# A change to a kernel

A Trainium2 kernel in raw Bass. Each change is traced through the code before it is run; then its result is given, and at the end why.

## The inputs

From the reference program:

~~~python
kernel_name = 'mk_xattn_ffn_d2_seqx_r8_b5cb1b'
~~~

The reference program's inputs, by name, type and shape:

~~~text
x: float32 [4, 512, 128]
ctx_1024: float32 [4, 77, 128]
mask_Bx1xSxS2_ik1: int32 [4, 1, 512, 77]
L0_xattn_W_q: float32 [128, 128]
L0_xattn_b_q: float32 [128]
L0_xattn_W_k: float32 [128, 128]
L0_xattn_b_k: float32 [128]
L0_xattn_W_v: float32 [128, 128]
L0_xattn_b_v: float32 [128]
L0_xattn_W_o: float32 [128, 128]
L0_xattn_b_o: float32 [128]
L0_ffn_ln1_g: float32 [128]
L0_ffn_ln1_b: float32 [128]
L0_ffn_ln2_g: float32 [128]
L0_ffn_ln2_b: float32 [128]
L0_ffn_wq: float32 [128, 128]
L0_ffn_bq: float32 [128]
L0_ffn_wk: float32 [128, 128]
L0_ffn_bk: float32 [128]
L0_ffn_wv: float32 [128, 128]
L0_ffn_bv: float32 [128]
L0_ffn_wo: float32 [128, 128]
L0_ffn_bo: float32 [128]
L0_ffn_gate_w: float32 [128, 8]
L0_ffn_gate_b: float32 [8]
L0_ffn_w1: float32 [8, 128, 512]
L0_ffn_b1: float32 [8, 512]
L0_ffn_w2: float32 [8, 512, 128]
L0_ffn_b2: float32 [8, 128]
L1_xattn_Wq: float32 [128, 128]
L1_xattn_bq: float32 [128]
L1_xattn_Wkv: float32 [128, 256]
L1_xattn_bkv: float32 [256]
L1_xattn_Wo: float32 [128, 128]
L1_xattn_bo: float32 [128]
L1_ffn_w_router: float32 [128]
L1_ffn_W1: float32 [128, 512]
L1_ffn_b1: float32 [512]
L1_ffn_W2: float32 [512, 128]
L1_ffn_b2: float32 [128]
~~~

## The kernel

This version passes the check below. Parts that the changes do not touch are left out, as marked.

~~~python
from contextlib import ExitStack
import concourse.bass as bass
from concourse import mybir
F32 = mybir.dt.float32
BF16 = mybir.dt.bfloat16
I32 = mybir.dt.int32
ALU = mybir.AluOpType
ACT = mybir.ActivationFunctionType
AX = mybir.AxisListType
B, S, D, SC = 4, 512, 128, 77
H = 16
DK = D // H
P = 128
NT = S // P
G, HG = 4, 4
NE, F = 8, 512
NF = F // P
TOPK = S // 2
EPS = 1e-5
PROD = 9 * DK
ALIBI = 6
CORNER = S - (S - SC) - 1
BIG = 2.0 ** 60
QSCALE = DK ** -0.5
MAXROW = P - 3
SCP = 96
W_NAMES = ["q0", "k0", "v0", "o0", "q1", "k1", "v1", "o1", "q2", "k2", "v2", "o2"]
C_NAMES = ["bq0", "bk0", "bq1", "bk1", "bq2", "bk2", "g1", "c1", "g2", "c2"]
R_NAMES = ["bv0", "bo0", "bv1", "bo1", "bv2", "bo2", "fb2", "router"]
RING = 3
NPROBS = [8, 4]
LEAD = 8
KINDS = {
    "load": (None, [("sp", 2.0)], []),
    "ctx": ("act_took", [("pe", 0.2), ("act", 0.3)], ["load"]),
    "mask": ("act_took", [("dve", 0.4), ("pe", 0.4), ("act", 0.5)], ["load"]),
    "z": ("act_took", [("pe", 0.9), ("act", 0.5)], ["norm"]),
    "q": ("act_took", [("pe", 1.0), ("act", 0.5)], ["z"]),
    "k": ("act_took", [("pe", 1.0), ("act", 0.5)], ["z"]),
    "rows": ("act_took", [("pe", 0.5), ("act", 0.5), ("dma", 2.5)], ["parts"]),
    "o": ("act_took", [("pe", 0.9), ("act", 0.5)], ["heads"]),
    "hot": ("act_took", [("pe", 0.5), ("act", 0.5)], ["logit"]),
    "ctxkv": ("dve_took", [("pe", 0.4), ("dve", 0.4)], ["ctx"]),
    "v": ("dve_took", [("pe", 0.9), ("dve", 0.9)], ["z"]),
    "heads": ("dve_took", [("pe", 0.9), ("dve", 0.5)], ["strips"]),
    "attn": ("dve_took", [("pe", 0.9), ("dve", 0.6)], ["o"]),
    "logit": ("dve_took", [("pe", 0.4), ("dve", 1.0)], ["z"]),
    "bias": ("dve_took", [("pe", 0.4), ("dve", 0.6)], ["hot"]),
    "rank": ("dve_took", [("pe", 0.9), ("dve", 6.0)], ["score"]),
    "max": ("max_taken", [("pe", 0.25), ("dve", 0.6)], ["split", "ctxsplit"]),
    "exp": ("probs", [("pe", 0.25), ("act", 0.48)], ["rows"]),
    "up": ("mid", [("pe", 0.9), ("act", 0.6)], ["z"]),
    "fup": ("mid", [("pe", 0.9), ("act", 0.6)], ["z"]),
    "split": (None, [("dve", 2.2), ("dma", 8.0)], ["q", "k"]),
    "ctxsplit": (None, [("dve", 0.8), ("dma", 8.0)], ["ctxkv"]),
    "parts": (None, [("dve", 0.6)], ["max"]),
    "pv": (None, [("pe", 0.8)], ["exp"]),
    "strips": (None, [("act", 0.5)], ["pv"]),
    "stats": (None, [("dve", 1.9), ("pool", 1.0)], ["attn", "acc", "load", "norm"]),
    "norm": (None, [("dve", 0.9)], ["stats"]),
    "residual": (None, [("pool", 1.0)], []),
    "base": (None, [("dve", 0.6)], []),
    "down": (None, [("pe", 0.9)], ["up", "fup"]),
    "acc": (None, [("dve", 1.0)], ["down"]),
    "score": (None, [("dve", 2.0), ("act", 1.5)], ["norm"]),
    "sum": (None, [("dve", 1.2)], ["down", "score"]),
    "out": (None, [("dve", 1.1)], ["sum"]),
}
USES_RING = {k for k, kind in KINDS.items() if kind[0]}
class Step:
    def __init__(self, st, kind, a=0, x=0):
        self.st, self.kind, self.a, self.x = st, kind, a, x
        self.n, self.bank, self.freed = 0, None, None
def attention_steps(st, a):
    steps, groups = [], G
    per = HG * NT if a == 1 else NT
    exps = HG * NT if a == 1 else HG
    emitted = 0
    def add(kind, x=0):
        steps.append(Step(st, kind, a, x))
    def take(n):
        nonlocal emitted
        for _ in range(n):
            if emitted < groups * per:
                add("max", emitted)
            emitted += 1
            if a == 1:
                if emitted % per == 0 and emitted <= groups * per:
                    add("parts", emitted // per - 1)
                if emitted % per == 3 and per < emitted < (groups + 1) * per:
                    add("rows", emitted // per - 1)
    if a == 1:
        take(per + LEAD)
    else:
        take(groups * per)
        add("parts")
        add("rows")
    total = groups * exps
    for e in range(total + 12):
        if e < total:
            add("exp", e)
            if a == 1:
                take(1)
        if e >= 5 and (e - 5) % HG == 0 and (e - 5) // HG < total // HG:
            k = (e - 5) // HG
            add("pv", k)
            if (k + 1) % (exps // HG) == 0:
                add("strips", (k + 1) // (exps // HG) - 1)
        if e >= exps + 4 and (e - exps - 4) % exps == 3 and (e - exps - 4) // exps < groups:
            add("heads", (e - exps - 4) // exps)
    have = {s.x for s in steps if s.kind == "heads"}
    for g in range(groups):
        if g not in have:
            add("heads", g)
    add("o")
    add("attn")
    return steps
def stream_steps(st):
    steps = []
    def add(kind, a=0, x=0):
        steps.append(Step(st, kind, a, x))
    if st == 0:
        add("load")
        add("ctx")
        add("mask")
        add("ctxkv")
        add("stats", 0)
        add("ctxsplit")
        add("norm", 0)
        add("residual", 0)
        add("z", 0)
        add("q", 0)
        add("split", 0, 0)
        steps += attention_steps(0, 0)
        add("stats", 1)
        add("norm", 1)
        add("stats", 2)
        add("residual", 1)
        add("norm", 2)
        add("z", 1)
        add("q", 1)
        add("k", 1)
        add("v", 1)
        add("split", 1, 0)
        add("split", 1, 1)
        steps += attention_steps(0, 1)
    else:
        add("load")
        add("stats", 0)
        add("base")
        add("norm", 0)
        add("z", 0)
        add("ctx")
        add("logit")
        add("up", 0, (0, 0))
        add("up", 0, (0, 1))
        add("hot")
        add("ctxkv")
        add("bias")
        add("ctxsplit")
        tiles = [(e, f) for e in range(NE) for f in range(NF)]
        for n, (e, f) in enumerate(tiles):
            if n + 2 < len(tiles):
                add("up", 0, tiles[n + 2])
            add("down", 0, (e, f))
            if f == NF - 1:
                add("acc", 0, e)
        add("stats", 1)
        add("residual", 2)
        add("norm", 1)
        add("z", 2)
        add("q", 2)
        add("split", 2, 0)
        steps += attention_steps(1, 2)
        add("stats", 2)
        add("norm", 2)
        add("z", 3)
        add("score")
        add("fup", 0, 0)
        add("fup", 0, 1)
        add("rank")
        for f in range(NF):
            if f + 2 < NF:
                add("fup", 0, f + 2)
            add("down", 1, (0, f))
        add("sum")
        add("out")
    seen = {}
    for s in steps:
        key = KINDS[s.kind][0] or s.kind
        s.n = seen.get(key, 0)
        seen[key] = s.n + 1
    ring = [s for s in steps if s.kind in USES_RING]
    for u, s in enumerate(ring):
        s.bank = u % RING
        if u >= RING:
            before = ring[u - RING]
            s.freed = (KINDS[before.kind][0], before.n + 1)
        else:
            before = [b for v, b in enumerate(ring) if v % RING == s.bank][-1]
            s.freed = (KINDS[before.kind][0], 0)
    return steps, seen
STEPS, TOTAL = zip(*[stream_steps(st) for st in range(2)])
def merged():
    free = {}
    done = [{}, {}]
    bank_free = [{}, {}]
    at, order = [0, 0], []
    starts = {}
    def start(q):
        ready = [done[q.st].get(k, 0.0) for k in KINDS[q.kind][2]]
        if q.kind == "exp" and q.a == 1:
            ready = [starts.get(("rows", q.x // (HG * NT)), 0.0)]
        if q.bank is not None:
            ready.append(bank_free[q.st].get(q.bank, 0.0))
        engine = KINDS[q.kind][1][0][0]
        return max([free.get(engine, 0.0)] + ready)
    while any(at[st] < len(STEPS[st]) for st in range(2)):
        ways = [(start(STEPS[st][at[st]]), at[st] / len(STEPS[st]), st) for st in range(2) if at[st] < len(STEPS[st])]
        when, _, st = min(ways)
        q = STEPS[st][at[st]]
        at[st] += 1
        order.append(q)
        for engine, us in KINDS[q.kind][1]:
            when = when if engine == "dma" else max(when, free.get(engine, 0.0))
            when += us
            if engine != "dma":
                free[engine] = when
        done[st][q.kind] = when
        if q.kind == "rows" and q.a == 1:
            starts["rows", q.x] = when
        if q.bank is not None:
            bank_free[st][q.bank] = when
    return order
def find(st, kind, a=None, x=None):
    return next(s for s in STEPS[st] if s.kind == kind and a in (None, s.a) and x in (None, s.x))
def build(nc, t):
    ctx = ExitStack()
    def sb(name, shape, dt=F32):
        return ctx.enter_context(nc.sbuf_tensor(name, shape, dt))
    def bank(name):
        return ctx.enter_context(nc.psum_tensor(name, [P, 512], F32))
    def sem(name):
        return ctx.enter_context(nc.semaphore(name))
    with ctx:
        w_sb = sb("w_sb", [P, len(W_NAMES), D])
        W = {n: w_sb[:, k, :] for k, n in enumerate(W_NAMES)}
        c_sb = sb("c_sb", [P, len(C_NAMES)])
        C = {n: c_sb[:, k:k + 1] for k, n in enumerate(C_NAMES)}
        qbias = sb("qbias", [P, 3])
        r_sb = sb("r_sb", [P, len(R_NAMES), D])
        R = {n: r_sb[:, k, :] for k, n in enumerate(R_NAMES)}
        gate_w = sb("gate_w", [P, NE])
        gate_b = sb("gate_b", [P, NE])
        w1 = sb("w1", [P, NE, F])
        b1 = sb("b1", [P, NE, NF])
        w2 = sb("w2", [P, NE, NF, D])
        b2 = sb("b2", [NE, D])
        fw1 = sb("fw1", [P, F])
        fb1 = sb("fb1", [P, NF])
        fw2 = sb("fw2", [P, NF, D])
        ident = sb("ident", [P, P])
        identb = sb("identb", [P, P], BF16)
        eye4 = sb("eye4", [SC, HG, SC], BF16)
        lower = sb("lower", [P, P])
        falling = sb("falling", [P, NE])
        halfneg = sb("halfneg", [P, NT])
        slopes = sb("slopes", [SC, 3, H, SC], BF16)
        corner = sb("corner", [SC, P], BF16)
        x0 = sb("x0", [P, NT, D])
        x1 = sb("x1", [P, NT, D])
        u1 = sb("u1", [P, NT, D])
        y = sb("y", [P, NT, D])
        x2 = sb("x2", [P, NT, D])
        x3 = sb("x3", [P, NT, D])
        mask_in = sb("mask_in", [P, NT, SC], I32)
        mask_neg = sb("mask_neg", [P, NT, SC], BF16)
        maskT = sb("maskT", [SCP, S], BF16)
        logit = sb("logit", [P, NT, NE])
        top = sb("top", [P, NT])
        hot = sb("hot", [P, NT, NE])
        pick = sb("pick", [P, NT, NE])
        hotT = sb("hotT", [NE, S])
        score = sb("score", [P, NT])
        junk = sb("junk", [P, S])
        counts = sb("counts", [P, NT, 3])
        rank = sb("rank", [P, NT])
        esig = sb("esig", [P, NT])
        weight = sb("weight", [P, NT])
        kp = sb("kp", [P, 3, S], BF16)
        qst01 = sb("qst01", [P, H, S], BF16)
        qst = [qst01, qst01, sb("qst2", [P, H, S], BF16)]
        kst = [sb("kst0", [P, H, SCP], BF16), sb("kst1", [P, H, S], BF16), sb("kst2", [P, H, SCP], BF16)]
        vx = [sb("vx0", [SCP, 1, H, 32]), sb("vx1", [P, NT, H, 32]), sb("vx2", [SCP, 1, H, 32])]
        class Stream:
            def __init__(self, st):
                def own(name, shape, dt=F32):
                    return sb(f"{name}_{st}", shape, dt)
                self.z = own("z", [P, NT, D])
                self.zT = own("zT", [P, S])
                self.res = own("res", [P, NT, D])
                self.stats = own("stats", [P, NT, 6])
                self.meanvar = own("meanvar", [P, NT, 2])
                self.vareps = own("vareps", [P, NT])
                self.rstd = own("rstd", [P, NT])
                self.lin = own("lin", [P, S])
                self.rest = own("rest", [P, S])
                self.qp = own("qp", [P, 3, S], BF16)
                self.ctx_in = own("ctx_in", [SC, D])
                self.ctxT = own("ctxT", [P, SC])
                self.kc = own("kc", [P, SC])
                self.kcr = own("kcr", [P, SC])
                self.kcp = own("kcp", [P, 3, SC], BF16)
                self.negmax = own("negmax", [P, NT, H])
                self.negrest = own("negrest", [P, NT, H])
                self.negp = own("negp", [P, NT, 3, H], BF16)
                self.mT = own("mT", [3 * H, S], BF16)
                self.probs = own("probs", [P, NPROBS[st], S])
                self.strips = self.lin
                self.rden = own("rden", [P, NT, HG])
                self.ring = [bank(f"ring{st}_{k}") for k in range(RING)]
                self.acc = bank(f"acc{st}")
        streams = [Stream(0), Stream(1)]
        mid = streams[1].probs
        counted = {
            "sync": "x_loaded ctx_loaded mask_loaded kctx_filled q_filled k_filled rows_filled stored",
            "tensor": "for_act for_dve max_scores scores for_mid pv_done down_done",
            "scalar": "act_took probs mid strips_ready sig_ready",
            "vector": "dve_took max_taken mask_num var_ready z_ready split_done kctx_parts kctx_lin max_parts "
                      "base_ready acc_done score_ready weight_ready summed out_ready",
            "gpsimd": "rstd_ready res_ready",
        }
        batch_counts = [{
            "x_loaded": 16 * (1 - st), "ctx_loaded": 16, "mask_loaded": 16 * (1 - st), "kctx_filled": 16 * 9,
            "stored": 16 * st, "q_filled": 16 * 9 * (2 - st), "k_filled": 16 * 9 * (1 - st),
            "rows_filled": 16 * sum(q.kind == "rows" for q in STEPS[st]),
            "for_act": TOTAL[st]["act_took"], "for_dve": TOTAL[st]["dve_took"], "max_scores": TOTAL[st]["max_taken"],
            "scores": TOTAL[st]["probs"], "for_mid": TOTAL[st].get("mid", 0), "pv_done": TOTAL[st]["pv"],
            "down_done": TOTAL[st].get("down", 0), "strips_ready": G * (2 - st), "sig_ready": st,
            "mask_num": 1 - st, "var_ready": 3, "z_ready": 3, "split_done": TOTAL[st]["split"], "kctx_parts": 1,
            "kctx_lin": 1, "max_parts": TOTAL[st]["parts"], "base_ready": st, "acc_done": NE * st,
            "score_ready": st, "weight_ready": st, "summed": st, "out_ready": st,
            "rstd_ready": 3, "res_ready": TOTAL[st]["residual"],
            "act_took": TOTAL[st]["act_took"], "dve_took": TOTAL[st]["dve_took"], "max_taken": TOTAL[st]["max_taken"],
            "probs": TOTAL[st]["probs"], "mid": TOTAL[st].get("mid", 0),
        } for st in range(2)]
        signals = [{n: sem(f"{n}_{st}") for names in counted.values() for n in names.split()} for st in range(2)]
        sig0, sig1 = signals
        per_batch = {signals[st][n]: count for st in range(2) for n, count in batch_counts[st].items()}
        consts, consts2, ones, ones1, cleared, cleared1, padded, pool_chain, qbias_ready, dma_order = (
            sem(n) for n in ("consts", "consts2", "ones", "ones1", "cleared", "cleared1", "padded", "pool_chain",
                             "qbias_ready", "dma_order"))
        chains = [sem(f"dve_chain{k}") for k in range(3)]
        def start_at_one(eng, name):
            for st in range(2):
                for n in counted[name].split():
                    eng.sem_inc(signals[st][n], 1)
        def counter(eng):
            def at(semaphore, b, count):
                per = per_batch[semaphore]
                if isinstance(b, int):
                    return per * b + (1 + count)
                value = eng.alloc_register()
                eng.reg_add(value, eng.to_reg(per * b), 1 + count)
                return value
            return at
        def run(eng, body):
            for q in STEPS[0]:
                body(0, q, 0)
            with eng.Fori(0, B - 1) as j:
                for q in merged():
                    body(j + 1 if q.st == 0 else j, q, 1)
            for q in STEPS[1]:
                body(B - 1, q, 2)
        N_CONST, N_CONST2 = 7, 16
        block = ctx.enter_context(nc.Block())
        @block.sync
        def _(sp):
            start_at_one(sp, "sync")
            def constants():
                for dst, name in [(ident, "ident"), (halfneg, "halfneg"), (c_sb, "c"), (w_sb, "w"),
                                  (identb, "identb"), (eye4, "eye4")]:
                    sp.dma_start(dst[:], t[name]).then_inc(consts, 16)
                sp.dma_start(r_sb[:], t["r"].partition_broadcast(P)).then_inc(consts, 16)
                sp.wait_ge(cleared, 3)
                sp.dma_start(kst[0][MAXROW:P, :, 0:SC], t["kones"][:, :, 0:SC]).then_inc(ones, 16)
            def constants_of_later_steps():
                sp.wait_ge(cleared1, 3)
                sp.dma_start(kst[1][MAXROW:P], t["kones"]).then_inc(ones1, 16)
                sp.dma_start(kst[2][PROD:PROD + ALIBI, :, 0:SC], t["kalibi"]).then_inc(consts2, 16)
                sp.dma_start(kst[2][MAXROW:P, :, 0:SC], t["kones"][:, :, 0:SC]).then_inc(consts2, 16)
                sp.dma_start(qst[2][PROD:PROD + ALIBI], t["qalibi"]).then_inc(consts2, 16)
                sp.dma_start(gate_b[:], t["gate_b"].partition_broadcast(P)).then_inc(consts2, 16)
                for dst, name in [(slopes, "slopes"), (corner, "corner"), (fb1, "fb1"), (b1, "b1"), (b2, "b2"),
                                  (gate_w, "gate_w"), (lower, "lower"), (falling, "falling"), (w1, "w1"), (w2, "w2"),
                                  (fw1, "fw1"), (fw2, "fw2")]:
                    sp.dma_start(dst[:], t[name]).then_inc(consts2, 16)
            def spread(dst, parts, width, filled, is_query):
                for i3 in range(3):
                    for j3 in range(3):
                        row = (i3 * 3 + j3) * DK
                        to = dst[row:row + DK, :, 0:width]
                        sp.dma_start(to.rearrange("d h t -> d (h t)") if width == S else to,
                                     parts[:, i3 if is_query else j3, :]).then_inc(filled, 16)
            at = counter(sp)
            def body(b, q, section):
                st, v, sig = q.st, streams[q.st], signals[q.st]
                if q.kind == "load":
                    took = at(sig["for_act"], b, 0)
                    if st == 0:
                        masked, added = at(sig["mask_num"], b, 0), at(sig["res_ready"], b, 0)
                        sp.wait_ge(sig["mask_num"], masked)
                        sp.wait_ge(sig["res_ready"], added)
                    sp.wait_ge(sig["for_act"], took)
                    sp.sem_inc(dma_order, 1)
                    if st == 0:
                        sp.dma_start(x0[:], t["x"][bass.ds(b, 1)].rearrange("o (t p) d -> p (o t) d", p=P))\
                            .then_inc(sig0["x_loaded"], 16)
                    sp.dma_start(v.ctx_in[:], t["ctx"][bass.ds(b, 1)].rearrange("o k d -> (o k) d"))\
                        .then_inc(sig["ctx_loaded"], 16)
                    if st == 0:
                        sp.dma_start(mask_in[:], t["mask"][bass.ds(b, 1)].rearrange("o e (t p) k -> p (o e t) k", p=P))\
                            .then_inc(sig0["mask_loaded"], 16)
                    if section == 0:
                        constants()
                elif q.kind == "ctxsplit":
                    sp.wait_ge(sig["kctx_parts"], at(sig["kctx_parts"], b, 1))
                    spread(kst[2 * st], v.kcp, SC, sig["kctx_filled"], False)
                elif q.kind == "split":
# ... lines 430 to 432 left out
                    else:
                        spread(kst[1], kp, S, sig["k_filled"], False)
                elif q.kind == "rows":
                    nh, h0 = (HG, q.x * HG) if q.a == 1 else (H, 0)
                    sp.wait_ge(sig["act_took"], at(sig["act_took"], b, q.n + 1))
                    sp.dma_start(qst[q.a][MAXROW:P, h0:h0 + nh].rearrange("p h t -> p (h t)"),
                                 v.mT[0:3 * nh, :]).then_inc(sig["rows_filled"], 16)
                    if section == 0 and q.a == 0:
                        constants_of_later_steps()
                elif q.kind == "out":
# ... lines 443 to 449 left out
        def _(pool):
# ... lines 451 to 458 left out
            def body(b, q, section):
# ... lines 460 to 464 left out
                elif q.kind == "residual":
# ... lines 466 to 475 left out
                    nc.gpsimd.tensor_tensor(v.res[:], x[:], R[f"bo{q.a}"].unsqueeze(1).to_broadcast([P, NT, D]),
                                            ALU.add)\
                        .then_inc(sig["res_ready"], 1)
                    if section == 0 and q.a == 0:
                        pool.wait_ge(sig0["res_ready"], 1 + 1)
                        for k, clear in enumerate((kst[1][P // 2:P], kst[2][:], qst[2][P // 2:P])):
                            if k:
                                pool.wait_ge(cleared1, k)
# ... lines 484 to 487 left out
        def _(act):
# ... lines 489 to 493 left out
            def body(b, q, _):
                st, v, sig = q.st, streams[q.st], signals[q.st]
                if KINDS[q.kind][0] == "act_took":
                    src = v.ring[q.bank]
                    src_b = src[:, 0:256].bitcast(BF16)
# ... lines 499 to 501 left out
                    elif q.kind == "mask":
                        ins = nc.scalar.activation(maskT[0:SC], src_b[0:SC, :], ACT.Copy)
                    elif q.kind == "z" and (st, q.a) in ((0, 1), (1, 0)):
                        g, c = ("g1", "c1") if st == 0 else ("g2", "c2")
                        ins = nc.scalar.activation(v.zT[:], src[:], ACT.Identity, bias=C[c], scale=C[g])
                    elif q.kind in ("z", "o"):
                        ins = nc.scalar.activation(v.zT[:], src[:], ACT.Copy)
                    elif q.kind in ("q", "k"):
# ... lines 510 to 513 left out
                        else:
                            ins = nc.scalar.activation(v.lin[:], src[:], ACT.Identity, bias=C["bk1"])
                    elif q.kind == "rows":
                        nh = HG if q.a == 1 else H
                        rows = find(st, "parts", q.a, q.x).n
                        act.wait_ge(sig["rows_filled"], at(sig["rows_filled"], b, 16 * rows))
                        ins = nc.scalar.activation(v.mT[0:3 * nh, :], src_b[0:3 * nh, :], ACT.Copy)
                    elif q.kind == "hot":
                        ins = nc.scalar.activation(hotT[:], src[0:NE, :], ACT.Copy)
                    ins.then_inc(sig["act_took"], 1)
                elif q.kind == "exp":
                    rows = P if q.a == 1 else SCP
                    act.wait_ge(sig["scores"], at(sig["scores"], b, q.n + 1))
                    act.wait_ge(sig["pv_done"], at(sig["pv_done"], b, max(q.n - NPROBS[st] + HG, 0) // HG))
                    nc.scalar.activation(v.probs[0:rows, q.n % NPROBS[st]], v.ring[q.bank][0:rows, :], ACT.Exp)\
                        .then_inc(sig["probs"], 1)
                elif q.kind == "strips":
                    groups = G * (q.a if st == 0 else 0) + q.x
                    last = find(st, "pv", q.a, (q.x + 1) * (NT if q.a == 1 else 1) - 1)
                    act.wait_ge(sig["pv_done"], at(sig["pv_done"], b, last.n + 1))
                    before = [s for s in STEPS[st] if s.kind == "heads"]
                    act.wait_ge(sig["for_dve"], at(sig["for_dve"], b, before[groups - 1].n + 1 if groups else 0))
                    nc.scalar.activation(v.strips[:], v.acc[:], ACT.Copy).then_inc(sig["strips_ready"], 1)
                elif q.kind == "up":
                    act.wait_ge(sig["for_mid"], at(sig["for_mid"], b, q.n + 1))
                    act.wait_ge(sig1["down_done"], at(sig1["down_done"], b, max(q.n - NF + 1, 0)))
                    e, f = q.x
                    nc.scalar.activation(mid[:, f], v.ring[q.bank][:], ACT.Relu, bias=b1[:, e, f:f + 1])\
                        .then_inc(sig["mid"], 1)
                elif q.kind == "fup":
                    act.wait_ge(sig["for_mid"], at(sig["for_mid"], b, q.n + 1))
                    nc.scalar.activation(mid[:, q.x], v.ring[q.bank][:], ACT.Gelu_apprx_tanh, bias=fb1[:, q.x:q.x + 1])\
# ... lines 546 to 551 left out
        def _(pe):
# ... lines 553 to 557 left out
            def transposes(dst, src, eye):
                for k in range(NT):
                    ins = nc.tensor.transpose(dst[:, k * P:(k + 1) * P], src(k), eye)
                return ins
            at = counter(pe)
            def body(b, q, section):
                st, v, sig = q.st, streams[q.st], signals[q.st]
                if st == 1 and not waited[0]:
                    waited[0] = True
                    pe.wait_ge(consts2, 16 * N_CONST2)
# ... lines 568 to 580 left out
                elif q.kind == "mask":
                    pe.wait_ge(sig0["mask_num"], at(sig0["mask_num"], b, 1))
                    transposes(dst_b[0:SC], lambda k: mask_neg[:, k, :], identb[:]).then_inc(sig["for_act"], 1)
                elif q.kind == "z":
                    norm = [[0, 2], [0, None, 1, 2]][st][a]
                    pe.wait_ge(sig["z_ready"], at(sig["z_ready"], b, norm + 1))
                    transposes(dst, lambda k: v.z[:, k, :], ident[:]).then_inc(sig["for_act"], 1)
                elif q.kind in ("q", "k"):
                    pe.wait_ge(sig["act_took"], at(sig["act_took"], b, find(st, "z", a).n + 1))
                    nc.tensor.matmul(dst[:], W[f"{q.kind}{a}"], v.zT[:], start=True, stop=True)\
                        .then_inc(sig["for_act"], 1)
                elif q.kind == "v":
# ... lines 593 to 595 left out
                    ins.then_inc(sig["for_dve"], 1)
                elif q.kind == "max":
                    if section == 0 and x == 0:
                        pe.wait_ge([ones, ones1][a], 16)
                    if x == 0:
# ... lines 601 to 607 left out
                    else:
# ... lines 609 to 621 left out
                        for c in range(HG):
                            h = g * HG + c
                            ins = nc.tensor.matmul(dst[:, c * SC:(c + 1) * SC], qst[a][0:MAXROW, h, k * P:(k + 1) * P],
                                                   kst[a][0:MAXROW, h, 0:SC], start=first and c == 0, stop=True,
                                                   skip_group_check=True)
                    ins.then_inc(sig["max_scores"], 1)
                elif q.kind == "rows":
                    nh = HG if a == 1 else H
                    pe.wait_ge(sig["max_parts"], at(sig["max_parts"], b, find(st, "parts", a, x).n + 1))
                    for k in range(NT):
                        cols = v.negp[:, k].rearrange("p a h -> p (a h)")
                        for r0 in range(0, 3 * nh, 32):
                            r1 = min(3 * nh, r0 + 32)
                            ins = nc.tensor.transpose(dst_b[r0:r1, k * P:(k + 1) * P], cols[:, r0:r1], identb[:])
                    ins.then_inc(sig["for_act"], 1)
                elif q.kind == "exp":
                    if a == 1:
                        g, k, c = x // (HG * NT), x % (HG * NT) // HG, x % HG
# ... lines 640 to 657 left out
                    ins.then_inc(sig["scores"], 1)
                elif q.kind == "pv":
                    pe.wait_ge(sig["probs"], at(sig["probs"], b, HG * (q.n + 1)))
                    g, k = divmod(x, NT) if a == 1 else (x, 0)
# ... lines 662 to 669 left out
                    for c in range(HG):
                        ins = nc.tensor.matmul(v.acc[32 * c:32 * c + 32, :], vx[a][:, k, g * HG + c, :],
                                               v.probs[0:m, (HG * q.n + c) % NPROBS[st], :], start=k == 0,
                                               stop=(k == NT - 1 or a != 1))
                    ins.then_inc(sig["pv_done"], 1)
                elif q.kind == "heads":
                    pe.wait_ge(sig["strips_ready"], at(sig["strips_ready"], b, G * (a if st == 0 else 0) + x + 1))
                    transposes(dst, lambda k: v.strips[:, k * P:(k + 1) * P], ident[:])\
                        .then_inc(sig["for_dve"], 1)
                elif q.kind == "o":
                    pe.wait_ge(sig["dve_took"], at(sig["dve_took"], b, find(st, "heads", a, G - 1).n + 1))
                    transposes(dst, lambda k: v.z[:, k, :], ident[:]).then_inc(sig["for_act"], 1)
                elif q.kind == "attn":
                    pe.wait_ge(sig["act_took"], at(sig["act_took"], b, find(st, "o", a).n + 1))
# ... lines 684 to 693 left out
                elif q.kind == "hot":
                    pe.wait_ge(sig1["dve_took"], at(sig1["dve_took"], b, find(1, "logit").n + 1))
                    transposes(dst[0:NE], lambda k: hot[:, k, :], ident[:]).then_inc(sig1["for_act"], 1)
                elif q.kind == "bias":
                    pe.wait_ge(sig1["act_took"], at(sig1["act_took"], b, find(1, "hot").n + 1))
# ... lines 699 to 701 left out
                    ins.then_inc(sig1["for_dve"], 1)
                elif q.kind in ("up", "fup"):
                    if q.kind == "up":
                        e, f = x
                        weights = w1[:, e, f * P:(f + 1) * P]
# ... lines 707 to 710 left out
                    nc.tensor.matmul(dst[:], weights, v.zT[:], start=True, stop=True).then_inc(sig1["for_mid"], 1)
                elif q.kind == "down":
                    e, f = x
                    pe.wait_ge(sig1["mid"], at(sig1["mid"], b, q.n + 1))
                    if f == 0:
                        if a == 0 and e == 0:
                            pe.wait_ge(sig1["summed"], at(sig1["summed"], b, 0))
                        elif a == 0:
# ... lines 719 to 722 left out
                    for k in range(NT):
                        ins = nc.tensor.matmul(v.acc[:, k * P:(k + 1) * P], mid[:, f, k * P:(k + 1) * P], weights,
                                               start=(f == 0 and k == 0), stop=(f == NF - 1), skip_group_check=True)
                    ins.then_inc(sig1["down_done"], 1)
                elif q.kind == "rank":
                    pe.wait_ge(sig1["score_ready"], at(sig1["score_ready"], b, 1))
                    transposes(dst, lambda k: score[:, k:k + 1].to_broadcast([P, P]), ident[:])\
                        .then_inc(sig1["for_dve"], 1)
            run(pe, body)
        @block.vector
        def _(dve):
# ... lines 734 to 745 left out
            LINKS = 91
            at = counter(dve)
            def body(b, q, section):
                st, v, sig = q.st, streams[q.st], signals[q.st]
                if st == 1 and not waited[0]:
                    waited[0] = True
                    dve.wait_ge(consts2, 16 * N_CONST2)
                def link(ins):
                    links[section] += 1
                    ins.then_inc(chains[section], 1)
                    turn = (b - 1 if st == 0 else b) if section == 1 else 0
                    dve.wait_ge(chains[section], LINKS * turn + links[section])
                def split(parts, src, rest):
                    link(nc.vector.tensor_copy(parts(0), src))
                    link(nc.vector.tensor_tensor(rest, src, parts(0), ALU.subtract))
                    link(nc.vector.tensor_copy(parts(1), rest))
                    return nc.vector.tensor_tensor(parts(2), rest, parts(1), ALU.subtract)
                a, x = q.a, q.x
                src = v.ring[q.bank] if q.bank is not None else None
                if KINDS[q.kind][0] == "dve_took":
                    dve.wait_ge(sig["for_dve"], at(sig["for_dve"], b, q.n + 1))
                if q.kind == "mask":
# ... lines 768 to 779 left out
                elif q.kind == "ctxsplit":
                    dve.wait_ge(sig["kctx_lin"], at(sig["kctx_lin"], b, 1))
                    dve.wait_ge(sig["kctx_filled"], at(sig["kctx_filled"], b, 0))
                    split(lambda p3: v.kcp[:, p3], v.kc[:], v.kcr[:]).then_inc(sig["kctx_parts"], 1)
                elif q.kind == "stats":
                    xin = [[x0, x1, u1], [y, x2, x3]][st][a]
# ... lines 786 to 813 left out
                elif q.kind == "split":
# ... lines 815 to 820 left out
                    parts = v.qp if x == 0 else kp
                    split(lambda p3: parts[:, p3, :], v.lin[:], v.rest[:]).then_inc(sig["split_done"], 1)
                elif q.kind == "v":
                    for k in range(NT):
# ... lines 825 to 827 left out
                    ins.then_inc(sig["dve_took"], 1)
                elif q.kind == "max":
                    dve.wait_ge(sig["max_scores"], at(sig["max_scores"], b, q.n + 1))
                    if a == 1:
                        h, k = divmod(x, NT)
                        if x % (HG * NT) == 0:
                            dve.wait_ge(sig["max_parts"], at(sig["max_parts"], b, find(st, "parts", 1, h // HG).n))
                        nc.vector.tensor_reduce(v.negmax[:, k, h % HG:h % HG + 1], src[:], AX.X, ALU.max,
                                                negate=True).then_inc(sig["max_taken"], 1)
                    else:
# ... lines 838 to 840 left out
                        nc.vector.tensor_reduce(v.negmax[:, k, g * HG:(g + 1) * HG],
                                                src[:, 0:HG * SC].rearrange("p (h k) -> p h k", k=SC),
                                                AX.X, ALU.max, negate=True).then_inc(sig["max_taken"], 1)
                elif q.kind == "parts":
                    nh = HG if a == 1 else H
                    last = find(st, "max", a, (HG * NT * (x + 1) if a == 1 else G * NT) - 1)
                    dve.wait_ge(sig["max_taken"], at(sig["max_taken"], b, last.n + 1))
                    before = [s for s in STEPS[st] if s.kind == "rows"]
                    dve.wait_ge(sig["for_act"], at(sig["for_act"], b, before[q.n - 1].n + 1 if q.n else 0))
                    parts = v.negp[:].rearrange("p k a h -> p k (a h)")[:, :, 0:3 * nh]\
                        .rearrange("p k (a h) -> p k a h", a=3)
                    split(lambda p3: parts[:, :, p3, :], v.negmax[:, :, 0:nh], v.negrest[:, :, 0:nh])\
                        .then_inc(sig["max_parts"], 1)
                elif q.kind == "heads":
                    dve.wait_ge(sig["dve_took"], at(sig["dve_took"], b, q.n))
                    view = src[:].rearrange("p (t c j) -> p t c j", t=NT, j=32)
# ... lines 857 to 861 left out
                elif q.kind == "attn":
                    dve.wait_ge(sig["res_ready"], at(sig["res_ready"], b, find(st, "residual", a).n + 1))
                    dst = [x1, y, x3][a]
                    if st == 0 and section:
                        dve.wait_ge(sig1["base_ready"], at(sig1["base_ready"], b - 1, 1))
                        dve.wait_ge(sig1["z_ready"], at(sig1["z_ready"], b - 1, 1))
# ... lines 868 to 874 left out
                elif q.kind == "logit":
                    link(nc.vector.tensor_tensor(logit[:], src[:, 0:NT * NE].rearrange("p (t e) -> p t e", e=NE),
                                                 gate_b[:].unsqueeze(1).to_broadcast([P, NT, NE]), ALU.add))
                    link(nc.vector.tensor_reduce(top[:], logit[:], AX.X, ALU.max))
                    link(nc.vector.tensor_tensor(pick[:], logit[:], top[:].unsqueeze(2).to_broadcast([P, NT, NE]),
                                                 ALU.is_equal))
                    link(nc.vector.tensor_tensor(pick[:], pick[:],
                                                 falling[:].unsqueeze(1).to_broadcast([P, NT, NE]), ALU.mult))
                    link(nc.vector.tensor_reduce(top[:], pick[:], AX.X, ALU.max))
                    nc.vector.tensor_tensor(hot[:], falling[:].unsqueeze(1).to_broadcast([P, NT, NE]),
                                            top[:].unsqueeze(2).to_broadcast([P, NT, NE]), ALU.is_equal)\
                        .then_inc(sig1["dve_took"], 1)
                elif q.kind == "bias":
                    dve.wait_ge(sig1["base_ready"], at(sig1["base_ready"], b, 1))
                    nc.vector.tensor_tensor(x2[:], x2[:], src[:].rearrange("p (t d) -> p t d", d=D), ALU.add)\
                        .then_inc(sig1["dve_took"], 1)
                elif q.kind == "acc":
                    dve.wait_ge(sig1["down_done"], at(sig1["down_done"], b, NF * (x + 1)))
                    if x:
# ... lines 894 to 896 left out
                    for k in range(NT):
                        ins = nc.vector.scalar_tensor_tensor(
                            out=x2[:, k, :], in0=v.acc[:, k * P:(k + 1) * P], scalar=hot[:, k, x:x + 1],
                            in1=x2[:, k, :], op0=ALU.mult, op1=ALU.add)
                    ins.then_inc(sig1["acc_done"], 1)
# ... lines 902 to 923 left out
                elif q.kind == "sum":
# ... lines 925 to 933 left out
                    nc.vector.tensor_tensor(junk[:].rearrange("p (t d) -> p t d", d=D),
                                            v.acc[:].rearrange("p (t d) -> p t d", d=D),
                                            R["fb2"].unsqueeze(1).to_broadcast([P, NT, D]), ALU.add)\
                        .then_inc(sig1["summed"], 1)
# ... lines 938 to 947 left out
def shape_constants():
    import numpy as np
    bf = np.dtype("bfloat16")
    def parts(a):
        out, rest = [], a.astype(np.float32)
        for _ in range(3):
            p = rest.astype(bf)
            out.append(p)
            rest = rest - p.astype(np.float32)
        return out
    slope = np.array([2.0 ** (-8.0 * (h + 1) / H) for h in range(H)], np.float32)
    eye = np.eye(SC, dtype=np.float32)
# ... lines 960 to 964 left out
    return {
# ... lines 966 to 972 left out
        "falling": np.tile(np.arange(NE, 0, -1).astype(np.float32), (P, 1)),
# ... lines 974 to 978 left out
def kernel(**inputs):
# ... lines 980 to 1007 left out
    tensors = {k: nc.dram_tensor(f"in_{k}", v.shape, mybir.dt.from_np(v.dtype), kind="ExternalInput").ap()
               for k, v in arrays.items()}
    tensors["out"] = nc.dram_tensor("out_dram", (B, S, D), F32, kind="ExternalOutput").ap()
    build(nc, tensors)
    result = run_bass_kernel_spmd(nc, [{f"in_{k}": v for k, v in arrays.items()}], core_ids=[0])
    return result.results[0]["out_dram"]
~~~

## The check

Each version is built for the chip and then run in the instruction-level simulator with its race detector on. The run must end, and the outputs must be finite and agree with the reference within bounds. A version can fail by a data race, a semaphore race, a deadlock, NaN or inf, wrong values, a read of memory that it has not written, or a refusal by the build. The simulator fills memory that was never written with NaN and refuses most reads of bytes that still belong to an earlier tile. The race detector takes semaphore waits and drains, with what follows from them, as order. Queue order serves between TensorE's matmuls and transposes, except in the row-tile case below; on another engine it does not order a compute instruction's write after an earlier compute instruction's read, whatever the distance. It also counts as data races, when nothing orders them, two engines on one PSUM bank and 32-partition quadrant, reads included; two matmuls from different row tiles of one tiling mode into one bank and quadrant; and two Pool instructions in which different Q7 cores both read or both write the same 16 partitions, the cores being counted from each operand's start partition. A wait on an engine's compute instruction covers its earlier compute instructions. Most reads of SBUF or PSUM bytes last written under another tensor's name are refused, padding included.

## Change 1, to the kernel above

~~~diff
--- before.py
+++ after.py
@@ -66,6 +66,8 @@
     "sum": (None, [("dve", 1.2)], ["down", "score"]),
     "out": (None, [("dve", 1.1)], ["sum"]),
 }
+HOP = 0.1
+BIAS = [30.0, 30.0]
 USES_RING = {k for k, kind in KINDS.items() if kind[0]}
 class Step:
     def __init__(self, st, kind, a=0, x=0):
@@ -205,30 +207,33 @@
     free = {}
     done = [{}, {}]
     bank_free = [{}, {}]
-    at, order = [0, 0], []
-    starts = {}
+    taken, order = [0, 0], []
     def start(q):
-        ready = [done[q.st].get(k, 0.0) for k in KINDS[q.kind][2]]
-        if q.kind == "exp" and q.a == 1:
-            ready = [starts.get(("rows", q.x // (HG * NT)), 0.0)]
+        seen = done[q.st]
+        ready = [seen[k][-1] for k in KINDS[q.kind][2] if k in seen]
+        if q.kind == "exp":
+            ready = [seen["rows"][-1 if q.a != 1 else (0 if q.st else 1) + q.x // (HG * NT)]]
+        elif q.kind == "pv":
+            ready = [seen["exp"][HG * (q.n + 1) - 1]]
+        elif q.kind == "down":
+            ready = [(seen["up"] + seen.get("fup", []))[q.n]]
+            if q.x[1] == 0 and q.x[0]:
+                ready.append(seen["acc"][q.x[0] - 1])
         if q.bank is not None:
             ready.append(bank_free[q.st].get(q.bank, 0.0))
-        engine = KINDS[q.kind][1][0][0]
-        return max([free.get(engine, 0.0)] + ready)
-    while any(at[st] < len(STEPS[st]) for st in range(2)):
-        ways = [(start(STEPS[st][at[st]]), at[st] / len(STEPS[st]), st) for st in range(2) if at[st] < len(STEPS[st])]
-        when, _, st = min(ways)
-        q = STEPS[st][at[st]]
-        at[st] += 1
+        return max([free.get(KINDS[q.kind][1][0][0], 0.0)] + [r + HOP for r in ready])
+    while any(taken[st] < len(STEPS[st]) for st in range(2)):
+        ways = [(start(q), BIAS[st] * taken[st] / len(STEPS[st]), st, q) for st in range(2)
+                for q in STEPS[st][taken[st]:taken[st] + 1]]
+        when, _, st, q = min(ways, key=lambda way: (way[0] + way[1], way[2]))
+        taken[st] += 1
         order.append(q)
-        for engine, us in KINDS[q.kind][1]:
-            when = when if engine == "dma" else max(when, free.get(engine, 0.0))
+        for k, (engine, us) in enumerate(KINDS[q.kind][1]):
+            when = when if engine == "dma" else max(when + HOP * (k > 0), free.get(engine, 0.0))
             when += us
             if engine != "dma":
                 free[engine] = when
-        done[st][q.kind] = when
-        if q.kind == "rows" and q.a == 1:
-            starts["rows", q.x] = when
+        done[st].setdefault(q.kind, []).append(when)
         if q.bank is not None:
             bank_free[st][q.bank] = when
     return order
~~~

### Trace

1. The hunks, in order.
 - Hunk 1 adds the module constants `HOP = 0.1` and `BIAS = [30.0, 30.0]`. No buffer or semaphore.
 - Hunk 2, first part: `at`/`starts` in `merged()` become `taken`, and `done[st][kind]` becomes a list of finish times.
 - Hunk 2, `start(q)`: new index expressions for `exp`, `pv`, `down`; each ready time gains `HOP`.
 - Hunk 2, selection: the key is now start time plus 30 times progress, ties by stream.
 - Hunk 2, engine times: a step's later engines start `HOP` later.
 - No instruction, operand, bank, semaphore count or shape is edited. Only the interleaving of the two streams in the `nc`-traced `Fori` body can change.

2. Names. `BIAS` and `HOP` are read only inside `merged()`. The step kind is the string `"bias"`, and `BIG` is a separate name. `STEPS` and `TOTAL` do not depend on them, so `q.n`, `q.bank` and `q.freed` stay as before. No printed line of `merged()` still uses `at` or `starts`.

3. Can `seen["rows"][...]` go out of range? For stream 0, a=0: `take(16)`, `parts`, `rows`, then the exps, so index -1 exists. For a=1 the index is 1 + x//16, with list entry 0 being the a=0 rows. `take(24)` adds rows 0 when `emitted` is 19, before exp 0. After exp e, `emitted` is 25+e, so rows 1 comes at 35 (e=10), rows 2 at 51 (e=26), rows 3 at 67 (e=42). They are first needed at e=16, 32 and 48. The last trip, e=63, reads index 1+3=4 of a five-entry list. Stream 1 runs only a=2 and reads -1 after its own rows. In range.

4. Can `seen["exp"][HG * (q.n + 1) - 1]` go out of range? For a=0, pv 0 is added after exp 5 and needs index 3; pv 3 comes at e=17 and needs 15, with 16 exps present. For a=1, pv 4 needs index 19, the fourth exp of a=1, and comes after its sixth. A middle one, n=11, needs 47, and k=7 is added at e=33, when 16+34=50 exist. The last, n=19, needs 79 of 80. `done` appends each step's time before the next of that stream is considered, so the lists match the step order. In stream 1, n=0..3 follow the a=0 pattern.

5. The `down` index: `(seen["up"] + seen.get("fup", []))[q.n]`. Two `up` steps precede the loop and `up` n+2 is added before `down` n, so entry n exists for n=0..31. `down` 32 is f=0 of a=1; by then 32 ups and at least three fups exist. `down` 35 needs fup 3, added at f=1. For f=0 and e>0 `seen["acc"][e - 1]` was added right after `down (e-1, 3)`. With a=1 `q.x[0]` is 0, so that branch is skipped. Every `down` has a tuple `q.x`. No exception arises.

6. Selection. `ways` holds the next step of each stream through a slice of at most one item. The key `(way[0] + way[1], way[2])` differs in the stream number, so `Step` objects are never compared. `taken[st] += 1` advances one stream by one, so each stream's own order survives and every step appears once. The computation is deterministic, so all engines that call `run` obtain the same order.

7. Deadlock: does a step now wait on one later in the merged order? Waits within a stream point to earlier steps of that stream or to an earlier batch, and that order is kept. The printed cross-stream waits are those of `attn` in stream 0: `dve.wait_ge(sig1["base_ready"], at(sig1["base_ready"], b - 1, 1))` and the same for `z_ready`. With b = j+1 they need `base` and `norm 0` of stream 1 in the same loop iteration j, earlier on the vector queue. This is the one order that the new key could break.

8. Trace of the key. Stream 0 has 11+48+11+162=232 steps, stream 1 has 152. First, both loads start at 0 and the tie takes stream 0; sp is then free at 2.0. Next, stream 0's `ctx` has key 2.1+30/232=2.23 and stream 1's `load` 2.0+0, so load 1 is second and ends at 4.0. Stream 1's `stats` can start from 4.1 with key about 4.3, then `base` and `norm` are entries 2 and 3, with progress terms of at most 0.6.

9. Stream 0's first `attn` is entry 58, with a progress term of 30*58/232=7.5. Before it come `ctxsplit` and `split`, each charged 8.0 of DMA, then 16 `max` steps and 2.5 of `rows` DMA. Its modelled start lies well past 20. While stream 0's `max` waits for `split`, the smaller key belongs to stream 1, so `base` and `norm 0` are taken long before entry 58. The second `attn` is entry 231. The question of step 7 is settled for both: the wait meets increments already earlier in the queue.

10. Data under that wait at `attn` a=1: `y`. Stream 1 reads it in `stats 0`, and the `base` and `norm` bodies are left out. `attn` a=1 overwrites `y` only after `base_ready` and `z_ready` of batch j, which are semaphore waits, not queue luck. Moving steps does not weaken them.

11. The vector chain. `links[section] += 1` counts in trace order and `LINKS * turn + links[section]` uses turn j for both streams (`b - 1` for stream 0, `b` for stream 1). The number of links per iteration is the sum over the same steps, so 91 holds in any interleaving, and the values rise along the one vector queue. The lines setting `links` are left out, yet reordering does not alter a total.

12. Could an unlinked vector write after read have been ordered only by the other stream's link? `qp`, `lin`, `z`, `negp`, `probs`, `ring`, `acc` and `kcp` are per stream; `logit`, `hot`, `pick`, `x2` appear in printed lines of stream 1 only; `kp` and `mask_neg` in stream 0 only. Printed same-stream hazards carry their own waits, such as `dve.wait_ge(sig["max_taken"], ...)` before `parts` and `dve.wait_ge(sig["dve_took"], at(sig["dve_took"], b, q.n))` in `heads`. Some vector bodies are left out, so this is not fully closed by printed lines.

13. PSUM. Each stream owns `ring{st}_0..2` and `acc{st}`, eight banks in all. The PSUM page of the Trainium skill makes a collision a matter of bank and quadrant, so steps of different streams moved next to each other cannot collide. Within a stream, `freed` is unchanged.

14. DMA and Pool. `dma_order` is raised at `load`; no printed line waits on it. Load 0 then load 1 open both the old order (at 2.0 the smaller progress wins) and the new one. The filled semaphores are per stream, so another stream's DMA cannot satisfy a wait; the DMA page of the Trainium skill warns of exactly that for a shared semaphore. `pool_chain` is used in left-out lines; its counting is not visible.

15. `waited[0]` places the `consts2` wait at stream 1's first step, still load 1 in the loop; the DMAs are issued in section 0 at `rows`, earlier.

16. Weighing: the list indices hold, streams keep their internal order, and the sole printed cross-stream order is respected by a wide margin. The riskiest access is stream 0's write of `y` beside stream 1's reads, closed by the `base_ready` and `z_ready` waits. What is left is an unseen hazard tied to interleaving on the vector or Pool queue. A pass is the forecast.

Verdict before the run: it passes the check (chance of passing: 90 in 100).

### Result

The version deadlocked.

~~~text
DeadlockException: Deadlock detected!
simulate(): machine quiescent with 7 timeline(s) still parked — deadlock:
  Core 0: ACT waits for PE, PE waits for ACT.
  The program has branches, so an instruction said to be still to come may never run.
  Core 0: ACT is stuck at I-1662 (Activation, kernel.py:541): for_dve_1 (Sem146) is 5 and must be >= 6. PE I-2864 (Matmult, kernel.py:696) adds 1 on each pass of its loop, and PE is stuck in that loop at I-4559; 17 more instructions would add to it.
  Core 0: PE is stuck at I-4559 (RegisterAlu, just before kernel.py:640): probs_0 (Sem116) is 137 and must be >= 138. ACT I-879 (Activation, kernel.py:533) adds 1 on each pass of its loop, and ACT is stuck in that loop at I-1662; 79 more instructions would add to it.
  Core 0: SP is stuck at I-296 (DMACopy, kernel.py:443): act_took_0 (Sem115) is 27 and must be >= 28. ACT I-772 (Activation, kernel.py:506) adds 1 on each pass of its loop, and ACT is stuck in that loop at I-1662; 13 more instructions would add to it.
  Core 0: PL is stuck at I-433 (TensorTensor, kernel.py:468): var_ready_1 (Sem160) is 3 and must be >= 4. DVE I-5887 (TensorScalarPtr, kernel.py:809) adds 1 on each pass of its loop, and DVE is stuck in that loop at I-6884; 5 more instructions would add to it.
  Core 0: DVE is stuck at I-6884 (RegisterAlu, just before kernel.py:862): for_dve_1 (Sem146) is 5 and must be >= 6. PE I-2864 (Matmult, kernel.py:696) adds 1 on each pass of its loop, and PE is stuck in that loop at I-4559; 17 more instructions would add to it.
~~~

## Trying a fix

ACT is at stream 1's `strips` 2 of batch 0: `for_dve_1` is 5, but `heads` 1 makes it 6. `attention_steps` places that `strips` at e=13 and its `heads` at e=15. The new key in `merged()` puts stream 0's exps 40 to 42 and `rows` 3 between. PE's `rows` needs the bank of exp 40, `probs_0` 138 = 1+80+57; ACT cannot reach that exp, nor PE `heads` 1. Step 7 denied such forward waits. Stream 1's exp 4 likewise waits for pv 0, placed after exp 5, because `NPROBS` is 4. A repair must place each awaited step first; doing so in `attention_steps` keeps the new key and serves every interleaving. The rule for a=1 already does so.

~~~diff
--- before.py
+++ after.py
@@ -99,4 +99,6 @@
         add("rows")
     total = groups * exps
+    lag = 3 if st else 5
+    heads_at = exps + (7 if a == 1 else 2)
     for e in range(total + 12):
         if e < total:
@@ -104,11 +106,11 @@
             if a == 1:
                 take(1)
-        if e >= 5 and (e - 5) % HG == 0 and (e - 5) // HG < total // HG:
-            k = (e - 5) // HG
+        if e >= lag and (e - lag) % HG == 0 and (e - lag) // HG < total // HG:
+            k = (e - lag) // HG
             add("pv", k)
             if (k + 1) % (exps // HG) == 0:
                 add("strips", (k + 1) // (exps // HG) - 1)
-        if e >= exps + 4 and (e - exps - 4) % exps == 3 and (e - exps - 4) // exps < groups:
-            add("heads", (e - exps - 4) // exps)
+        if e >= heads_at and (e - heads_at) % exps == 0 and (e - heads_at) // exps < groups:
+            add("heads", (e - heads_at) // exps)
     have = {s.x for s in steps if s.kind == "heads"}
     for g in range(groups):
~~~

For a=0, `strips` g falls at e=5+4g; for a=2 at 3+4g. `heads` g falls at 6+4g, before the next `strips` in both. Stream 1's pv k now precedes exp 4k+4, and its index into `seen["exp"]` exists. The a=1 positions, step totals and 91 links stay, and ring releases are recomputed. The remaining risk is another forward wait or an order relied on in left-out lines; a pass is likely. Chance of passing: 86 in 100.

The patched version passed the check.

The pass confirms that the patched orders end together; no run tested the `lag` hunk alone, and the version was not run on a chip. The patch cures the fault and keeps the new key. It gives up lookahead: fewer exps stand between `strips` and `heads` of groups 0 and 1 for a=0 and a=2, and PE no longer issues exp 4k+4 and 4k+5 before stream 1's pv k. "A repair must place each awaited step first" is too strong: restricting the merge inside such gaps would also do. "Serves every interleaving" is too strong as well: stream 0's `attn` still waits for `base` and `norm` 0 of stream 1, so a merge that put `attn` before them on the vector queue would deadlock. The wait by which PE's `rows` takes its bank is in left-out lines; it is read from `q.freed` and from the message's `probs_0` count of 138.

## Why change 1 failed

The deciding rule, from the code and the message: a wait on a later step is safe only if nothing that the producer's engine does up to and including that step needs, directly or through other engines, work queued behind the waiter. The old merge order met it, as its pass shows; nothing in `merged()` enforced it. A chip would hang too: the TensorE page of the Trainium skill calls ACT strict FIFO and has matmuls complete in program order.

The trace in hindsight. Step 7 went wrong: "Waits within a stream point to earlier steps of that stream or to an earlier batch". It was asserted without setting the wait in `strips` against the order in `attention_steps`. For a=0 and a=2 the printed lines show strips 0 to 3 at e=5, 9, 13, 17 and heads 0 to 3 at e=11, 15, 19, 23, while strips x+1 waits for heads x. Alone, stream 1 escapes narrowly: exp 14, exp 15 and heads 1 reuse the banks of heads 0, exp 12 and exp 13; the vector engine frees the first, and the two exps are ahead of strips 2 on ACT.

Step 7 also took the cross-stream waits of `attn` for the one order at risk, so step 9 proved the wrong margin, and step 16 rested on internal order being kept. That order was indeed kept, and it held the forward wait. The per-stream buffers of step 12 bear on data hazards only; the shared ACT and PE queues still tie the streams.

To carry over. When a change reorders two step streams that share in-order engine queues, list each wait whose producer can come later in the merged order, in its own stream or in the other, and check that nothing on the producer's engine up to and including that producer needs, directly or through other engines, work queued behind the waiter.
